# A change to a kernel

A Trainium2 kernel in raw Bass. Each change is traced through the code before it is run; then its result is given, and at the end why.

## The inputs

From the reference program:

~~~python
kernel_name = 'mk_decoder_postln_d1_seqx_r4_5dc5e0'
~~~

The reference program's inputs, by name, type and shape:

~~~text
x: float32 [4, 512, 256]
ctx_512: float32 [4, 512, 128]
L0_attn_emb_weight: float32 [32, 16]
L0_attn_qkv_w: float32 [3072, 256]
L0_attn_o_w: float32 [256, 1024]
L0_xattn_Wk: float32 [256, 256]
L0_xattn_bk: float32 [256]
L0_xattn_Wq: float32 [256, 256]
L0_xattn_bq: float32 [256]
L0_xattn_Wv: float32 [256, 256]
L0_xattn_bv: float32 [256]
L0_xattn_Wck: float32 [128, 256]
L0_xattn_bck: float32 [256]
L0_xattn_Wcq: float32 [256, 256]
L0_xattn_bcq: float32 [256]
L0_xattn_Wcv: float32 [128, 256]
L0_xattn_bcv: float32 [256]
L0_xattn_Wp: float32 [256, 256]
L0_xattn_bp: float32 [256]
L0_ffn_W1: float32 [256, 64]
L0_ffn_b1: float32 [64]
L0_ffn_W2: float32 [64, 8]
L0_ffn_b2: float32 [8]
L0_ffn_Wa: float32 [8, 256, 1024]
L0_ffn_Wb: float32 [8, 1024, 256]
~~~

## The kernel

This version passes the check below. Parts that the changes do not touch are left out, as marked.

~~~python
from contextlib import ExitStack
import numpy as np
import concourse.bass as bass
from concourse import mybir
from concourse.alu_op_type import AluOpType as ALU
ACT = mybir.ActivationFunctionType
AX = mybir.AxisListType
F32, F16, I32 = mybir.dt.float32, mybir.dt.float16, mybir.dt.int32
P = 128
B, S, C, CC = 4, 512, 256, 128
NT = S // P
KC = C // P
H1, D1 = 16, 64
PAIRS = H1 // 2
H2, D2 = 16, 16
G2 = 4
GROUPS = H2 // G2
CG = G2 * D2
BUCKETS, MAX_DIST = 32, 128
BAND = 2 * S - P
LINE = 2 * S
# ... lines 22 to 28 left out
WS = 16.0
QS = WS * WS
MAXROW = 256.0
MASK = 2.0 ** 15
SC1 = D1 ** -0.5
SC2 = D2 ** -0.5
DMA = 16
def semaphores(nc, ctx, phase, names):
    return {n: ctx.enter_context(nc.semaphore(f"{phase}_{n}")) for n in names.split()}
class Transposed:
    def __init__(self, nc, ctx, name, banks, x_acc, ident, halves):
        self.sm = semaphores(nc, ctx, name, "pe hi out")
# ... lines 41 to 43 left out
    def tensor(self, pe, ready, first=0, end=B):
        for n, (b, k) in list(enumerate(self.steps))[first * KC:end * KC]:
            if k == 0:
                ready(pe, b)
            bank = self.banks[n % len(self.banks)]
            if n >= len(self.banks):
                pe.wait_ge(self.sm["out"], n + 1 - len(self.banks))
            for t in range(NT):
                o = (b * NT + t) * C + k * P
                mm = pe.transpose(bank[:, t * P:(t + 1) * P], self.x_acc[:, o:o + P], self.ident[:, :])
            mm.then_inc(self.sm["pe"], 1)
    def scalar(self, act, first=0, end=B):
        for n, (b, k) in list(enumerate(self.steps))[first * KC:end * KC]:
            act.wait_ge(self.sm["pe"], n + 1)
            act.activation(self.hi[:, k, b * S:(b + 1) * S], self.banks[n % len(self.banks)][:, :], ACT.Copy
                           ).then_inc(self.sm["hi"], 1)
    def vector(self, dve, first=0, end=B):
        for n, (b, k) in list(enumerate(self.steps))[first * KC:end * KC]:
            bank, xs = self.banks[n % len(self.banks)], slice(b * S, (b + 1) * S)
            dve.wait_ge(self.sm["hi"], n + 1)
            dve.tensor_tensor(self.lo[:, k, xs], bank[:, :], self.hi[:, k, xs], ALU.subtract).then_inc(self.sm["out"], 1)
# ... lines 65 to 68 left out
        self.sm = semaphores(nc, ctx, name, "stats aggr var root inv shift even odd")
# ... lines 70 to 74 left out
        sm, own = self.sm, range(b * NT, (b + 1) * NT)
# ... lines 76 to 88 left out
        sm, own = self.sm, slice(b * NT, (b + 1) * NT)
# ... lines 90 to 111 left out
class Second:
    def __init__(self, nc, ctx, x_acc):
        self.norm = LayerNorm(nc, ctx, "n1", x_acc)
        self.tri_q, self.identm, self.ident16, self.cx, self.held = (
            ctx.enter_context(nc.sbuf_tensor(f"a2_{n}", shape, F16))
# ... lines 117 to 119 left out
        self.whi, self.wlo = (self.held[:, SPARE + i * W2:SPARE + (i + 1) * W2] for i in range(2))
        self.sm = semaphores(nc, ctx, "a2", "pe_self act_self dve_self pe_cross act_cross dve_cross st_self st_cross moved")
        self.wost = ctx.enter_context(nc.sbuf_tensor("a2_wost", [P, PAIRS, C], F32))
# ... lines 123 to 126 left out
        self.braw, self.bias = (ctx.enter_context(nc.sbuf_tensor(f"a2_{n}", [P, 2 * GROUPS], F32)) for n in ("braw", "bias"))
# ... lines 128 to 130 left out
        mm = pe.matmul(out, w, x, start=first and i == 0, stop=last and i == len(steps) - 1)
# ... lines 132 to 161 left out
def attention_1(nc, io, x_acc, xhi, xlo, ident, second, lines32, lines16, far_lines, halves2):
    with ExitStack() as ctx:
        def sb(n, shape, dt=F32):
            return ctx.enter_context(nc.sbuf_tensor(f"a1_{n}", shape, dt))
        def bank(n):
            return ctx.enter_context(nc.psum_tensor(f"a1_{n}", [P, 512], F32))
        sm = semaphores(nc, ctx, "a1", "x0 x1 x2 x3 w0 w1 w2 w3 near0 near1 "
# ... lines 169 to 175 stand in the diff
        natk = second.natk
        wohi, wolo, wost = sb("wohi", [P, PAIRS, C], F16), sb("wolo", [P, PAIRS, C], F16), second.wost
        ones = sb("ones", [P, 1], F16)
        carrier = sb("carrier", [1, 4])
        near = sb("near", [P, H1, REACH])
        rtile = sb("rtile", [P, 3, 2, BAND], F16)
        nat = [sb(f"nat{p}", [P, 4, S], F16) for p in range(2)]
        q1 = [sb(f"q1{c}", [P, 2, S], F16) for c in range(3)]
        k1 = [sb(f"k1{c}", [P, 2, S], F16) for c in range(3)]
        q2 = [sb(f"q2{c}", [ROWS1, 2, S], F16) for c in range(3)]
        k2 = [sb(f"k2{c}", [ROWS1, 2, S], F16) for c in range(3)]
        v = [sb(f"v{c}", [P, NT, P]) for c in range(3)]
        junk = [sb(f"junk{p}", [P, S], F16) for p in range(2)]
        mx = [sb(f"mx{p}", [P, NT, 2], F16) for p in range(2)]
        pt = sb("pt", [P, RING, S])
        ps = [sb(f"ps{h}", [P, S]) for h in range(2)]
        psh = [sb(f"psh{h}", [P, 2, S], F16) for h in range(2)]
        r = [sb(f"r{p}", [P, 2, NT]) for p in range(2)]
        a16 = [sb(f"a16{p}", [P, 2, S], F16) for p in range(2)]
        part = [sb(f"part{i}", [P, C]) for i in range(4)]
# ... lines 196 to 202 stand in the diff
        flat = pt[:, :, :].rearrange("p a s -> p (a s)")
        CUTS, CUT = 8, 2 * W_UNIT
        w_cuts = [(n % KC, slice(n // KC * CUT, (n // KC + 1) * CUT)) for n in range(CUTS)]
        wst = [flat[:, n * CUT:(n + 1) * CUT] for n in range(CUTS)]
        turned = Transposed(nc, ctx, "t1", bank_e, x_acc, ident, (xhi, xlo))
        norm = second.norm
        W2_CUTS = [slice(i * (W2 // 2), (i + 1) * (W2 // 2)) for i in range(2)]
        w2_raw = wost[:, :, :].rearrange("p a c -> p (a c)")[:, 0:W2 // 2]
        craw = wost[:, :, :].rearrange("p a (t c) -> p (a t) c", c=CC)
        bank_br = [*bank_m, bank_a]
        UNITS = PAIRS * B
        SLOTS = UNITS + 4
        LAST = UNITS - 2
        MOVES = 13
        TURN2, CONTEXT2, SELF2, QUERIES2, KEYS2 = (0, 1), 2, 3, 4, 5
        def out_banks(u, qb):
# ... lines 219 to 224 stand in the diff
        def sync(sp):
            def load_toeplitz(u):
                if u >= 3:
                    sp.wait_ge(sm["dve_b"], 8 * (u - 3) + 8)
                sp.dma_start(rtile[:, u % 3, :, :], bass.AP(lines16.tensor, 2 * (u % PAIRS) * LINE, [[1, P], [LINE, 2], [1, BAND]])
                             ).then_inc(sm[f"rt{u % 3}"], DMA)
            def load_near(pair):
                h = slice(2 * pair, 2 * pair + 2)
                sp.dma_start(near[:, h, :], bass.AP(lines32.tensor, 2 * pair * S + NEAR_AT, [[1, P], [S, 2], [1, REACH]])
# ... lines 234 to 237 left out
            def load_w(n):
                k, cut = w_cuts[n]
                sp.dma_start(wst[n], io["qkv_wT"][k * P:(k + 1) * P, cut]).then_inc(sm[f"w{n // KC}"], DMA)
            def store_first(sp):
                sp.wait_ge(second.sm["dve_self"], 1)
                store_self(sp, second, halves2, 0)
                sp.wait_ge(second.sm["dve_cross"], 1)
# ... lines 245 to 273 stand in the diff
                pair, c, n = u % PAIRS, u % 3, nat[u % 2]
                if u >= 3:
                    sp.wait_ge(sm["pe_s"], 8 * (u - 3) + 8)
                sp.dma_start(q2[c][D1 + 2:ROWS1, :, :], bass.AP(far_lines.tensor, 2 * pair * S, [[H1 * S, 2 * NT], [S, 2], [1, S]])
# ... lines 278 to 290 left out
                if u == 0:
                    sp.dma_start(wost[:, :, :], io["o_wT"].rearrange("(h p) c -> p h c", p=P)).then_inc(sm["wo"], DMA)
                if u + 1 < UNITS:
                    load_toeplitz(u + 1)
                if u + 1 < PAIRS:
                    load_near(u + 1)
# ... lines 297 to 303 stand in the diff
                    sp.dma_start(w2_raw, io["w2"][:, W2_CUTS[1]]).then_inc(sm["w2_in"], DMA)
                if u == 12:
                    sp.wait_ge(sm["w2_lo"], 2)
                    sp.dma_start(craw, io["ctx"].rearrange("b (t p) c -> p (b t) c", p=P)).then_inc(sm["ld_ctx"], DMA)
            store_first(sp)
# ... lines 309 to 327 stand in the diff
                        pe.wait_ge(sm["act_rows"], 2 * u - 2)
                    turned.done(pe, u // PAIRS + 1)
                else:
                    pe.wait_ge(sm["dve_a"], 2 * u + 1)
                o, xs = u % PAIRS * W_UNIT + i * P, slice(u // PAIRS * S, (u // PAIRS + 1) * S)
                steps = [(w, x, k) for k in range(KC) for w, x in ((whi, xhi), (wlo, xhi), (whi, xlo))]
                for n, (w, x, k) in enumerate(steps):
# ... lines 335 to 346 left out
            def maximum(u, qb):
                n = nat[u % 2]
                if qb == 0:
                    pe.wait_ge(sm["act_a"], 2 * u + 2)
                    if u == 0:
                        pe.wait_ge(sm["st_ev"], 11)
# ... lines 353 to 357 left out
            def rows(u):
# ... lines 359 to 362 left out
                if u == 0:
                    pe.wait_ge(sm["ld_id16"], DMA)
# ... lines 365 to 367 left out
            def score(u, j):
# ... lines 369 to 378 left out
                pe.matmul(bank_s[h][:, :], k2[c][:, h, ks], q2[c][:, h, ::-1], start=False, stop=True).then_inc(sm["pe_s"], 1)
# ... lines 380 to 389 left out
            def sums(u):
                if u < UNITS - 1:
                    pe.wait_ge(sm["pool_lo"], 2 * u + 2)
                else:
                    pe.wait_ge(sm["dve_lo"], 2)
# ... lines 395 to 405 left out
                mm.then_inc(sm["pe_sum"], 1)
            def project_out(u, qb):
                n = 4 * u + qb
# ... lines 409 to 415 stand in the diff
                elif n > 4 * LAST + 1:
                    pe.wait_ge(sm["dve_e1"], n - 1 - 4 * LAST)
                elif n > 0:
# ... lines 419 to 421 left out
                for n, (i, w) in enumerate(((0, wohi), (0, wolo), (1, wohi))):
                    for h in range(2):
                        hd = slice(h * D1, (h + 1) * D1)
                        mm = pe.matmul(out_banks(u, qb)[h][:, 0:C], a16[u % 2][hd, i, tok], w[hd, u % PAIRS, :], start=n == 0,
# ... lines 426 to 428 left out
            def bridge(e):
                to = bank_br[e % 3]
# ... lines 431 to 434 left out
                else:
                    pe.wait_ge(sm["dve_br"], e - 2)
# ... lines 437 to 441 left out
                elif e == CONTEXT2:
                    pe.wait_ge(sm["ld_ctx"], DMA)
# ... lines 444 to 448 left out
                else:
                    pe.wait_ge(sm["dve_br"], TURN2[1] + 1)
                    at = [QK_AT + c * GROUPS * P if e == SELF2 else CQ_AT + c * C for c in range(KC)]
                    mm = product(pe, to[:, :], [(second.whi[:, o:o + P], second.wlo[:, o:o + P], xhi[:, c, 0:S], xlo[:, c, 0:S])
                                                for c, o in enumerate(at)])
                mm.then_inc(sm["pe_br"], 1)
            for t in range(SLOTS):
                for i in range(NT):
# ... lines 457 to 459 left out
                    if t < UNITS:
                        if i == 1:
                            proj_qk(t, 0)
                        if i == 2:
# ... lines 464 to 471 stand in the diff
                        rows(t - 2)
                    if i == 0 and 0 <= t - 4 < UNITS:
# ... lines 474 to 479 left out
                    if 0 <= u < UNITS:
                        pv(u, (i + 2) % 4)
# ... lines 482 to 488 stand in the diff
                act.activation(whi[:, k, cut], wst[n], ACT.Copy, scale=WS).then_inc(sm["wsa"], 1)
            def split_wo():
                act.wait_ge(sm["wo"], DMA)
                act.activation(wohi[:, :, :], wost[:, :, :], ACT.Copy, scale=WS).then_inc(sm["woa"], 1)
            def split_w2(n):
                act.wait_ge(sm["w2_in"], DMA * (n + 1))
                act.activation(second.whi[:, W2_CUTS[n]], w2_raw, ACT.Copy, scale=WS).then_inc(sm["w2_hi"], 1)
            def bridge(e):
                frm = bank_br[e % 3][:, :]
                act.wait_ge(sm["pe_br"], e + 1)
                if e in TURN2:
                    act.activation(xhi[:, e - TURN2[0], 0:S], frm, ACT.Copy).then_inc(sm["act_br"], 1)
                elif e == CONTEXT2:
                    act.activation(second.chi[:, 0:S], frm, ACT.Copy).then_inc(sm["act_br"], 1)
                else:
# ... lines 504 to 518 stand in the diff
                    act.wait_ge(sm["pe_b"], 8 * u - 8)
                    act.wait_ge(moved[(u - 2) % 3], MOVES * DMA * ((u - 2) // 3 + 1))
                act.activation(nat[u % 2][:, 2 * i, :], bank_a[:, :], ACT.Copy).then_inc(sm["act_a"], 1)
            def store_v(u):
# ... lines 523 to 525 left out
                act.activation(v[u % 3][:, :, :].rearrange("p a b -> p (a b)"), bank_a[:, :], ACT.Copy).then_inc(sm["act_v"], 1)
            def rows(u):
# ... lines 528 to 530 left out
                for h in range(2):
                    act.activation(q2[u % 3][D1:D1 + 2, h, :], bank_a[0:2, :], ACT.Copy
                                   ).then_inc(sm["act_rows"], 1)
            def exponential(u, j):
                n = 8 * u + j
                if n >= RING:
                    w, jw = divmod(n - RING, 8)
# ... lines 538 to 544 stand in the diff
                act.wait_ge(sm["pool_p"], 6 * u + 5 + h)
                if u > 0:
                    act.wait_ge(sm["pe_sum"], u)
                act.activation(psh[h][:, 0, :], ps[h][:, :], ACT.Copy).then_inc(sm["act_ps"], 1)
            def high_o(u):
# ... lines 550 to 553 left out
                act.activation(a16[u % 2][:, 0, :], bank_o[:, :], ACT.Copy, scale=1 / WS).then_inc(sm["act_o"], 1)
            def weigh(u, qb):
# ... lines 556 to 560 left out
                act.activation(part[n % 4][:, :], bank_e[1][:, 0:C], ACT.Identity, scale=r[u % 2][:, 1, qb:qb + 1]
                               ).then_inc(sm["act_x"], 1)
            for t in range(SLOTS):
                for i in range(NT):
# ... lines 565 to 568 left out
                        exponential(u, (i + 3) % 4 * 2)
                    if t < UNITS:
                        if i > 0 and i < 3:
# ... lines 572 to 585 stand in the diff
                    if 0 <= u < UNITS:
# ... lines 587 to 592 stand in the diff
                        split_w2(t // 10)
                    if (t, i) == (34, 0):
                        norm.root(act, 0)
                    if (t, i) == (34, 1):
                        norm.odd(act, 0)
# ... lines 598 to 612 stand in the diff
                                         ).then_inc(sm["w2_lo"], 1)
            def bridge(e):
                frm = bank_br[e % 3][:, :]
                dve.wait_ge(sm["act_br"], e + 1)
                if e in TURN2:
                    k = e - TURN2[0]
                    dve.tensor_tensor(xlo[:, k, 0:S], frm, xhi[:, k, 0:S], ALU.subtract).then_inc(sm["dve_br"], 1)
                elif e == CONTEXT2:
                    dve.tensor_tensor(second.clo[:, 0:S], frm, second.chi[:, 0:S], ALU.subtract).then_inc(sm["dve_br"], 1)
                else:
                    to, o = {SELF2: (second.nat, 0), QUERIES2: (second.natc, GROUPS), KEYS2: (natk, GROUPS + GROUPS // 2)}[e]
                    dve.scalar_tensor_tensor(to[:, 1, :], frm, second.bias[:, o:o + 1], to[:, 0, :], ALU.add, ALU.subtract
                                             ).then_inc(second.sm["dve_self" if e == SELF2 else "dve_cross"], 1)
# ... lines 626 to 637 stand in the diff
                dve.tensor_tensor(n[:, 2 * i + 1, :], bank_a[:, :], n[:, 2 * i, :], ALU.subtract).then_inc(sm["dve_a"], 1)
            def maximum(u, qb):
                if qb == 0 and u > 1:
# ... lines 641 to 649 left out
            def add_bias(u, j):
# ... lines 651 to 655 left out
                dve.tensor_tensor(bank_s[h][:, first:end], bank_s[h][:, first:end],
                                  near[:, u % PAIRS * 2 + h, at:at + end - first], ALU.add).then_inc(sm["dve_s"], 1)
# ... lines 658 to 666 left out
            def add_out(u, qb):
# ... lines 668 to 671 left out
                if u > LAST:
                    dve.wait_ge(sm["dve_e1"], 4 * (u - 1 - LAST) + qb + 1)
                o = (u // PAIRS * NT + qb) * C
                dve.scalar_tensor_tensor(x_acc[:, o:o + C], out_banks(u, qb)[0][:, 0:C], r[u % 2][:, 0, qb:qb + 1], x_acc[:, o:o + C],
                                         ALU.mult, ALU.add).then_inc(sm["dve_x"], 1)
                if u >= LAST:
                    dve.wait_ge(sm["pe_e1"], 4 * u + qb + 1)
                    dve.wait_ge(sm["dve_x"], 4 * u + qb + 1)
                    dve.scalar_tensor_tensor(x_acc[:, o:o + C], out_banks(u, qb)[1][:, 0:C], r[u % 2][:, 1, qb:qb + 1], x_acc[:, o:o + C],
                                             ALU.mult, ALU.add).then_inc(sm["dve_e1"], 1)
            for t in range(SLOTS):
                for i in range(NT):
                    u = t - 2 if i > 0 else t - 3
                    if i == 2 and 0 <= t - 3 < UNITS:
                        low_o(t - 3)
                    if 0 <= u < UNITS:
# ... lines 688 to 701 stand in the diff
                        invert(t - 4)
                    if 0 <= t - 1 < UNITS:
                        maximum(t - 1, i)
# ... lines 705 to 708 left out
                    if t == 11 and i == 1:
                        dve.wait_ge(sm["cst2"], 3 * DMA)
                        dve.tensor_scalar(second.bias[:, :], second.braw[:, :], WS, None, ALU.mult).then_inc(sm["bias"], 1)
# ... lines 712 to 721 left out
        def gpsimd(pool):
            pool.memset(ones[:, :], WS).then_inc(sm["ones"], 1)
# ... lines 724 to 733 left out
            def low_sum(u, h):
                pool.wait_ge(sm["act_ps"], 2 * u + h + 1)
                pool.tensor_tensor(psh[h][:, 1, :], ps[h][:, :], psh[h][:, 0, :], ALU.subtract).then_inc(sm["pool_lo"], 1)
            def add_out(u, qb):
                n = 4 * u + qb
                pool.wait_ge(sm["act_x"], n + 1)
# ... lines 740 to 745 stand in the diff
                    if 0 <= u < LAST:
                        add_out(u, (i + 3) % 4)
                    if i == 3 and 0 <= t - 2 < UNITS:
# ... lines 749 to 760 left out
def attention_2_and_experts(nc, io, x_acc, xhi, xlo, ident, second, halves2, out):
    with ExitStack() as ctx:
        def sb(n, shape, dt=F32):
            return ctx.enter_context(nc.sbuf_tensor(f"a2_{n}", shape, dt))
        def bank(n):
            return ctx.enter_context(nc.psum_tensor(f"a2_{n}", [P, 512], F32))
        def halves(buffer, first, shape):
            return buffer.bitcast(F16)[:, first:first + shape]
        sm = semaphores(nc, ctx, "a2", "pe_f act_f dve_f row pe_b dve_b dve_n pe_rows act_rows pe_s act_s pool_sel pe_o act_o pe_t dve_r "
                                       "dve_y pool_y ld_out vb cst fixed cleared added")
        sm.update(second.sm)
        ps = semaphores(nc, ctx, "post", "pe_y act_y pe_w dve_w stats aggr var root inv scaled pe_x act_x total dve_lo")
# ... lines 773 to 776 left out
        whi, wlo, chi, clo, bias = second.whi, second.wlo, second.chi, second.clo, second.bias
# ... lines 778 to 796 left out
        bank_m, bank_s = ([bank(f"{n}{i}") for i in range(3)] for n in "ms")
        bank_a, bank_o = bank("a"), bank("o")
# ... lines 799 to 816 left out
        HALF = KC * FF
# ... lines 818 to 846 left out
        CUTS = 4
        CUT = 2 * HALF // CUTS
# ... lines 849 to 885 left out
        before = dict(zip(uses[1:], uses))
# ... lines 887 to 892 left out
        def sync(sp):
# ... lines 894 to 929 left out
            for u in range(UNITS_E):
# ... lines 931 to 935 left out
                if u >= 2:
                    sp.wait_ge(ex["lo"], CUTS * (u - 1))
# ... lines 938 to 948 left out
        def tensor(pe):
            def make(n):
                b, part = fill(n)
                to = bank_s[n % 3]
# ... lines 953 to 1099 left out
            def upward(u, f):
                c3, b = u % TOPK, u // TOPK
                if f == 0:
                    pe.wait_ge(ex["lo"], CUTS * u + CUTS // 2)
                    if u % TOPK == 0:
                        pe.wait_ge(ps["dve_lo"], KC * (b + 1))
# ... lines 1106 to 1117 left out
            def downward(u, t, part):
                c3, tok = u % TOPK, slice(t * P, (t + 1) * P)
                if t == 0 and part == 0:
                    pe.wait_ge(ex["lo"], CUTS * u + CUTS)
# ... lines 1122 to 1178 left out
            for slot in SLOTS:
                for n in range(ROUNDS):
# ... lines 1181 to 1197 left out
                    if (slot, n) == (4, 4):
                        pe.wait_ge(ps["dve_lo"], KC * LAST - 1)
                        turn_x(LAST, 0, bank_a)
                    if (slot, n) == (4, 5):
                        pe.wait_ge(ps["dve_lo"], KC * LAST)
                        turn_x(LAST, 1, bank_o)
                    if (slot, n) == (4, 8):
                        pe.wait_ge(ps["dve_lo"], KC * B)
# ... lines 1206 to 1213 left out
        def scalar(act):
# ... lines 1215 to 1217 left out
            def make(n):
                b, part = fill(n)
                frm, xs = bank_s[n % 3], slice(b * S, (b + 1) * S)
# ... lines 1221 to 1223 left out
                elif part < 3:
                    act.activation(xhi[:, part - 1, xs], frm[:, :], ACT.Copy).then_inc(sm["act_f"], 1)
# ... lines 1226 to 1235 left out
            def high_cross(u):
# ... lines 1237 to 1240 left out
                act.activation(natc[:, 0, :], bank_a[:, :], ACT.Identity, bias=bias[:, o:o + 1]).then_inc(sm["act_cross"], 1)
            def rows(u):
# ... lines 1243 to 1245 left out
                act.activation(hr[:, :], bank_a[0:2 * G2, :], ACT.Copy).then_inc(sm["act_rows"], 1)
# ... lines 1247 to 1254 left out
            def out_of_bank(u, x):
# ... lines 1256 to 1258 left out
                act.activation(osb[x][:, :], bank_o[:, :], ACT.Copy).then_inc(sm["act_o"], 1)
            def turned_y(b, c, frm):
# ... lines 1261 to 1267 left out
                act.activation(yts[b][:, c, :], frm[:, :], ACT.Identity, bias=vb[:, c:c + 1]).then_inc(ps["act_y"], 1)
            def root_y(b, count=1):
                own_t = slice(b * NT, (b + count) * NT)
                act.wait_ge(ps["var"], b + count)
                act.activation(pr3[:, 1, own_t], pr3[:, 0, own_t], ACT.Sqrt, scale=0.25).then_inc(ps["root"], count)
            def turned_x(b, c, frm):
                act.wait_ge(ps["pe_x"], KC * b + c + 1)
                act.activation(xhi[:, c, b * S:(b + 1) * S], frm[:, :], ACT.Copy, scale=0.5).then_inc(ps["act_x"], 1)
            def route(r, part, frm):
# ... lines 1277 to 1281 left out
                elif part == 1:
# ... lines 1283 to 1285 left out
                    act.activation(ht[0:RH, 0:n], frm[0:RH, 16:16 + n], ACT.Tanh, bias=b1[:, :]).then_inc(rt["act"], 1)
                else:
                    act.wait_ge(rt["v"], STEPS * r + 2)
                    act.activation(p[0:n, :], frm[0:n, 32:32 + E], ACT.Exp, bias=top[0:n, 1:2]).then_inc(rt["act"], 1)
            def split(u, c):
# ... lines 1291 to 1301 left out
                act.activation(ewhi[c3][:, part], raw[i][:, part], ACT.Copy, scale=WS).then_inc(ex["hi"], 1)
            def gelu(u, f):
# ... lines 1304 to 1308 left out
                act.activation(h[f % 4], up[f % 4][:, :], ACT.Gelu_apprx_tanh, scale=1 / WS).then_inc(ex["act_h"], 1)
            def high(u, f):
                act.wait_ge(ex["act_h"], FT * u + f + 1)
                act.activation(hh[u % 2][:, f, :], h[f % 4], ACT.Copy).then_inc(ex["hh"], 1)
# ... lines 1313 to 1383 left out
        def vector(dve):
            dve.memset(bank_o[:, :], 0.0).then_inc(sm["cleared"], 1)
            dve.memset(ht[RH:RH + 1, :], 1.0).then_inc(rt["one"], 1)
            def make(n):
                b, part = fill(n)
                frm, xs = bank_s[n % 3], slice(b * S, (b + 1) * S)
                if part < 3:
                    hi, lo = (chi[:, xs], clo[:, xs]) if part == 0 else (xhi[:, part - 1, xs], xlo[:, part - 1, xs])
                    dve.wait_ge(sm["act_f"], n + 1)
                    dve.tensor_tensor(lo, frm[:, :], hi, ALU.subtract).then_inc(sm["dve_f"], 1)
            def low_self(u):
                dve.wait_ge(sm["act_self"], u)
                dve.scalar_tensor_tensor(nat[:, 1, :], bank_a[:, :], bias[:, u % GROUPS:u % GROUPS + 1], nat[:, 0, :],
                                         ALU.add, ALU.subtract).then_inc(sm["dve_self"], 1)
            def low_cross(u):
                dve.wait_ge(sm["act_cross"], u - 1)
                o = cross_bias(u)
                dve.scalar_tensor_tensor(natc[:, 1, :], bank_a[:, :], bias[:, o:o + 1], natc[:, 0, :],
                                         ALU.add, ALU.subtract).then_inc(sm["dve_cross"], 1)
            def maximum(u, i):
# ... lines 1404 to 1407 left out
                for h in range(2):
                    j, to = 32 * u + 2 * i + h, h * G2 + pair * 2 + x
# ... lines 1410 to 1412 left out
            def negative(u):
# ... lines 1414 to 1416 left out
                dve.tensor_scalar(mx16[:, :, :], mx[u % 2][:, :, :], -1 / MAXROW, None, ALU.mult).then_inc(sm["dve_n"], 1)
            def weigh(u, x):
# ... lines 1419 to 1424 left out
                dve.tensor_tensor(ys[x][:, :, :], back[:, :, 0:D2], r[x][:, :].unsqueeze(2).to_broadcast([P, NT * G2, D2]),
                                  ALU.mult).then_inc(sm["dve_y"], 1)
            def add_y(b, i, frm):
# ... lines 1428 to 1430 left out
                dve.tensor_tensor(x_acc[:, o:o + 2 * C], frm[:, :], x_acc[:, o:o + 2 * C], ALU.add).then_inc(ps["dve_w"], 1)
# ... lines 1432 to 1450 left out
            def low_x(b, c, frm):
                xs = slice(b * S, (b + 1) * S)
                dve.wait_ge(ps["act_x"], KC * b + c + 1)
                dve.tensor_reduce(totals[:, c, b:b + 1], frm[:, :], AX.X, ALU.add).then_inc(ps["total"], 1)
                dve.scalar_tensor_tensor(xlo[:, c, xs], frm[:, :], 0.5, xhi[:, c, xs], ALU.mult, ALU.subtract
                                         ).then_inc(ps["dve_lo"], 1)
# ... lines 1457 to 1495 left out
            def split_first(c):
# ... lines 1497 to 1502 left out
                dve.tensor_scalar(ewhi[0][:, part], raw[0][:, part], WS, None, ALU.mult).then_inc(ex["first"], 1)
# ... lines 1504 to 1506 left out
            def split(u, c):
                c3, part = u % TOPK, slice(c * CUT, (c + 1) * CUT)
                dve.wait_ge(ex["hi"], CUTS * (u - 1) + c + 1)
                dve.scalar_tensor_tensor(ewlo[c3][:, part], raw[u % 2][:, part], WS, ewhi[c3][:, part], ALU.mult, ALU.subtract
                                         ).then_inc(ex["lo"], 1)
            def low(u, f):
                dve.wait_ge(ex["hh"], FT * u + f + 1)
                dve.tensor_tensor(hl[u % 2][:, f, :], h[f % 4], hh[u % 2][:, f, :], ALU.subtract).then_inc(ex["hl"], 1)
# ... lines 1515 to 1668 left out
def decoder_layer(nc, io, out):
    nc.disable_value_cache = True
    lines32 = nc.dram_tensor("lines32", (H1, S), F32, kind="Internal").ap()
    lines16 = nc.dram_tensor("lines16", (H1, LINE), F16, kind="Internal").ap()
    far_lines = nc.dram_tensor("far_lines", (NT, 2, H1, S), F16, kind="Internal").ap()
    halves2 = nc.dram_tensor("halves2", (B * GROUPS, 2, P, 2 * S), F16, kind="Internal").ap()
    with ExitStack() as ctx:
        x_acc = ctx.enter_context(nc.sbuf_tensor("x_acc", [P, B * NT * C], F32))
        ident = ctx.enter_context(nc.sbuf_tensor("ident", [P, P], F32))
        with ExitStack() as halves:
            xhi = halves.enter_context(nc.sbuf_tensor("xhi", [P, KC, B * S], F16))
            xlo = halves.enter_context(nc.sbuf_tensor("xlo", [P, KC, B * S], F16))
            second = Second(nc, halves, x_acc)
            attention_1(nc, io, x_acc, xhi, xlo, ident, second, lines32, lines16, far_lines, halves2)
            attention_2_and_experts(nc, io, x_acc, xhi, xlo, ident, second, halves2, out)
def bucket_lines():
    offset = np.arange(LINE) - (S - 1)
    half, exact = BUCKETS // 2, BUCKETS // 4
    far = np.abs(offset)
    coeff = (half - exact) / np.log(MAX_DIST / exact)
# ... lines 1689 to 1695 stand in the diff
    blocks = []
    for kb in range(NT):
        first, last = kb * P - (FAR1 - 1), kb * P + P - 1 + FAR1 - 1
        blocks.append(np.where(q < first, hot[:, LINE - 2:LINE - 1], np.where(q > last, hot[:, 0:1], 0)))
    return np.concatenate([rev, hot[:, S // 2:S // 2 + S]] + blocks, 1)
def layouts(inp):
    f = np.float32
    g = {k: np.asarray(v) for k, v in inp.items()}
    io = {"x": g["x"], "ctx": g["ctx_512"], "emb": g["L0_attn_emb_weight"],
          "qkv_wT": g["L0_attn_qkv_w"].reshape(3, PAIRS, P, C).transpose(3, 1, 0, 2).reshape(C, -1), "o_wT": g["L0_attn_o_w"].T}
# ... lines 1706 to 1709 left out
    for kb in range(NT):
# ... lines 1711 to 1729 left out
        io[n] = np.concatenate([m.reshape(2, P // 2, P).transpose(1, 0, 2)] * 2)
# ... lines 1731 to 1746 left out
    io = {k: nc.dram_tensor(f"in_{k}", a.shape, mybir.dt.from_np(a.dtype), kind="ExternalInput").ap()
          for k, a in arrays.items()}
# ... lines 1749 to 1752 left out
~~~

## The check

Each version is built for the chip and then run in the instruction-level simulator with its race detector on. The run must end, and the outputs must be finite and agree with the reference within bounds. A version can fail by a data race, a semaphore race, a deadlock, NaN or inf, wrong values, a read of memory that it has not written, or a refusal by the build. The simulator fills memory that was never written with NaN and refuses most reads of bytes that still belong to an earlier tile.

## Change 1, to the kernel above

~~~diff
--- before.py
+++ after.py
@@ -169,7 +169,7 @@
                                        "rt0 rt1 rt2 ld_id ld_bias st_pe st_ev st_r st_l st_f wo cst wsa wsb woa wob ones "
                                        "pe_a act_a act_v dve_a moved0 moved1 moved2 pe_b dve_b pe_rows act_rows pe_s dve_s act_s pool_p act_ps "
                                        "pool_lo pe_sum dve_r pe_o act_o dve_o pe_e0 pe_e1 dve_x act_x pool_x "
-                                       "cst2 w2_in w2_hi w2_lo ld_ctx bias pe_br act_br dve_br dve_e1 dve_lo ld_id16")
+                                       "emb ld_emb wsp cst2 w2_in w2_hi w2_lo ld_ctx bias pe_br act_br dve_br dve_e1 dve_lo ld_id16")
         moved = [sm[f"moved{c}"] for c in range(3)]
         W_UNIT, RING = 3 * P, 12
         whi, wlo = sb("whi", [P, KC, PAIRS * W_UNIT], F16), second.early.rearrange("p (k w) -> p k w", k=KC)
@@ -196,7 +196,12 @@
         bank_a, bank_o = bank("a"), bank("o")
         bank_s, bank_m, bank_e = ([bank(f"{n}{i}") for i in range(2)] for n in "sme")
         scratch = near[:, :, :].rearrange("p h c -> p (h c)")
-        emb, hot = scratch[0:BUCKETS, 0:H1], scratch[0:BUCKETS, H1:H1 + 7 * S]
+        emb, rest = scratch[0:BUCKETS, 0:H1], scratch[0:BUCKETS, H1:2 * H1]
+        emb16 = scratch[0:BUCKETS, 2 * H1:4 * H1].bitcast(F16).rearrange("p (n h) -> p n h", h=H1)
+        hot = scratch[0:BUCKETS, 4 * H1:4 * H1 + 7 * S // 2].bitcast(F16)
+        bank_l = [*bank_s, *bank_m, *bank_s, bank_m[0]]
+        LINE_PARTS = [(0,), (0,), (0, 1, 2)] + NT * [(0, 1)]
+        OWN_CUTS = 2
         line_r = psh[0][0:H1, :, :].rearrange("p a s -> p (a s)")
         line_near = ps[0][0:H1, :]
         far_st = wost[:, :, :].rearrange("p a c -> p (a c)").bitcast(F16)[0:H1, :].rearrange("p (k i s) -> p k i s", k=NT, i=2)
@@ -219,6 +224,8 @@
             return bank_s if u >= LAST and qb % 2 == 1 else bank_e
         def bridge_at(t, i):
             return {(34, 3): (*TURN2, CONTEXT2), (35, 0): (SELF2,), (35, 1): (QUERIES2,), (35, 2): (KEYS2,)}.get((t, i), ())
+        def turned_at(t, i):
+            return {(0, 3): 1, (2, 0): 2, (3, 0): 3}.get((t, i))
         def near_columns(kb):
             first = S - 1 - (kb * P + P - 1 + FAR1 - 1)
             return max(first, 0), min(first + REACH, S), max(-first, 0)
@@ -245,29 +252,32 @@
                 store_cross(sp, second, halves2, 0, second.natc)
                 sp.wait_ge(second.sm["dve_cross"], 2)
                 store_cross(sp, second, halves2, 1, second.natk)
+            sp.dma_start(emb, io["emb"]).then_inc(sm["ld_emb"], DMA)
+            sp.dma_start(hot, io["buckets"]).then_inc(sm["ld_bias"], DMA)
             sp.dma_start(ident[:, :], io["ident"]).then_inc(sm["ld_id"], DMA)
             load_x(0)
             load_w(0)
             load_w(1)
-            sp.dma_start(emb, io["emb"]).then_inc(sm["ld_bias"], DMA)
-            sp.dma_start(hot, io["buckets"]).then_inc(sm["ld_bias"], DMA)
             for c in range(3):
                 sp.dma_start(k2[c][D1:ROWS1, :, :], io["select1"]).then_inc(sm["cst"], DMA)
             sp.dma_start(second.ident16[:, :], io["ident16"]).then_inc(sm["ld_id16"], DMA)
+            sp.wait_ge(sm["st_ev"], 2)
+            sp.dma_start(lines16, line_r).then_inc(sm["st_r"], DMA)
+            load_w(2)
+            sp.wait_ge(sm["st_ev"], 3)
+            sp.dma_start(lines32, line_near).then_inc(sm["st_l"], DMA)
+            load_w(3)
+            sp.wait_ge(sm["st_r"], DMA)
+            load_toeplitz(0)
             for b in range(1, B):
                 load_x(b)
-                load_w(2 * b)
-                load_w(2 * b + 1)
-            sp.wait_ge(sm["st_ev"], 2)
-            sp.dma_start(lines16, line_r).then_inc(sm["st_r"], DMA)
-            sp.wait_ge(sm["st_ev"], 3)
-            sp.dma_start(lines32, line_near).then_inc(sm["st_l"], DMA)
+                if b > 1:
+                    load_w(2 * b)
+                    load_w(2 * b + 1)
             sp.wait_ge(sm["st_ev"], 11)
             sp.dma_start(far_lines.rearrange("k i h s -> h k i s"), far_st).then_inc(sm["st_f"], DMA)
             sp.wait_ge(sm["st_pe"], 7)
-            sp.wait_ge(sm["st_r"], DMA)
             sp.wait_ge(sm["st_l"], DMA)
-            load_toeplitz(0)
             load_near(0)
             sp.wait_ge(sm["st_f"], DMA)
             for u in range(UNITS):
@@ -297,7 +307,7 @@
                 if u == 4:
                     for dst, name in ((second.tri_q[:, :, :], "tri_q"), (second.identm[:, :, :], "identm"), (second.braw[:, :], "b2")):
                         sp.dma_start(dst, io[name]).then_inc(sm["cst2"], DMA)
-                    sp.wait_ge(sm["wob"], 1)
+                    sp.wait_ge(sm["wob"], 2)
                     sp.dma_start(w2_raw, io["w2"][:, W2_CUTS[0]]).then_inc(sm["w2_in"], DMA)
                 if u == 8:
                     sp.wait_ge(sm["w2_lo"], 1)
@@ -309,19 +319,28 @@
         def x_ready(engine, b):
             engine.wait_ge(sm[f"x{b}"], DMA)
         def tensor(pe):
+            def line(i):
+                pe.wait_ge(sm["emb"], 1 if i < 2 else 4)
+                if i == 0:
+                    pe.wait_ge(sm["ld_bias"], DMA)
+                if i > 3:
+                    pe.wait_ge(sm["st_ev"], i - 3)
+                for n in LINE_PARTS[i]:
+                    mm = pe.matmul(bank_l[i][0:H1, :], emb16[:, n, :], hot[:, i * S:(i + 1) * S], start=n == 0,
+                                   stop=n == LINE_PARTS[i][-1])
+                mm.then_inc(sm["st_pe"], 1)
+            line(0)
+            line(1)
             pe.wait_ge(sm["ld_id"], DMA)
             turned.tensor(pe, x_ready, 0, 1)
-            pe.wait_ge(sm["ld_bias"], 2 * DMA)
-            for i, to in enumerate((*bank_s, bank_a, *bank_m, *bank_s)):
-                if i > 4:
-                    pe.wait_ge(sm["st_ev"], i - 4)
-                pe.matmul(to[0:H1, :], emb, hot[:, i * S:(i + 1) * S], start=True, stop=True).then_inc(sm["st_pe"], 1)
+            line(2)
             turned.done(pe, 1)
             def proj_qk(u, i):
                 if i == 0:
-                    pe.wait_ge(sm["wsb"], min(2 * (u % PAIRS // 2) + 2 if u < PAIRS else CUTS, CUTS))
-                    if u == 0:
-                        pe.wait_ge(sm["st_ev"], 3)
+                    if u < OWN_CUTS:
+                        pe.wait_ge(sm["wsb"], OWN_CUTS)
+                    elif u < PAIRS:
+                        pe.wait_ge(sm["wsp"], 2 * (u // 2 * KC))
                     if u == 1:
                         pe.wait_ge(sm["act_v"], 1)
                     if u > 1:
@@ -409,7 +428,7 @@
                 if qb == 0:
                     pe.wait_ge(sm["dve_o"], u + 1)
                     if u == 0:
-                        pe.wait_ge(sm["wob"], 1)
+                        pe.wait_ge(sm["wob"], 2)
                     pe.wait_ge(sm["dve_r"], u + 1)
                 if n == 4 * LAST + 1:
                     pe.wait_ge(sm["act_s"], 8 * UNITS)
@@ -464,8 +483,13 @@
                             proj_qk(t, 1)
                         if i == 3:
                             proj_v(t)
-                    if t < B - 1 and i == 0:
-                        turned.tensor(pe, x_ready, t + 1, t + 2)
+                    if t == 0 and i > 0:
+                        line(i + 2)
+                    if (t, i) == (0, 3):
+                        line(6)
+                    b = turned_at(t, i)
+                    if b is not None:
+                        turned.tensor(pe, x_ready, b, b + 1)
                     if 0 <= u < UNITS:
                         score(u, (i + 3) % 4 * 2 + 1)
                     if i == 0 and 0 <= t - 2 < UNITS:
@@ -482,7 +506,6 @@
                     for e in bridge_at(t, i):
                         bridge(e)
         def scalar(act):
-            turned.scalar(act, 0, 1)
             def split_w(n):
                 k, cut = w_cuts[n]
                 act.wait_ge(sm[f"w{n // KC}"], KC * DMA)
@@ -504,15 +527,24 @@
                     act.wait_ge(sm["pe_a"], 3 * UNITS)
                     to, o = {SELF2: (second.nat, 0), QUERIES2: (second.natc, GROUPS), KEYS2: (natk, GROUPS + GROUPS // 2)}[e]
                     act.activation(to[:, 0, :], frm, ACT.Identity, bias=second.bias[:, o:o + 1]).then_inc(sm["act_br"], 1)
+            def line(i):
+                act.wait_ge(sm["st_pe"], i + 1)
+                to = (line_r[:, 0:S], line_r[:, S:], line_near)[i]
+                act.activation(to, bank_l[i][0:H1, :], ACT.Copy).then_inc(sm["st_ev"], 1)
+            def far_line(kb):
+                act.wait_ge(sm["st_pe"], kb + 4)
+                act.wait_ge(sm["st_ev"], 2 * kb + 3)
+                act.activation(far_st[:, kb, 0, :], bank_l[3 + kb][0:H1, :], ACT.Copy).then_inc(sm["st_ev"], 1)
+            act.wait_ge(sm["ld_emb"], DMA)
+            act.activation(emb16[:, 0, :], emb, ACT.Copy, scale=QS / SC1).then_inc(sm["emb"], 1)
+            act.wait_ge(sm["emb"], 2)
+            act.activation(emb16[:, 1, :], rest, ACT.Copy).then_inc(sm["emb"], 1)
+            line(0)
+            line(1)
+            turned.scalar(act, 0, 1)
+            line(2)
             split_w(0)
             split_w(1)
-            for i, (to, frm) in enumerate(((line_r[:, 0:S], bank_s[0]), (line_r[:, S:], bank_s[1]), (line_near, bank_a))):
-                act.wait_ge(sm["st_pe"], i + 1)
-                act.activation(to, frm[0:H1, :], ACT.Copy).then_inc(sm["st_ev"], 1)
-            for kb in range(NT):
-                act.wait_ge(sm["st_pe"], kb + 4)
-                act.activation(far_st[:, kb, 0, :], (*bank_m, *bank_s)[kb][0:H1, :], ACT.Copy).then_inc(sm["st_ev"], 1)
-                act.wait_ge(sm["st_ev"], 2 * kb + 5)
             def evacuate(u, i):
                 act.wait_ge(sm["pe_a"], 3 * u + 1 + i)
                 if i == 0 and u > 1:
@@ -538,7 +570,10 @@
                     act.wait_ge(sm["pe_o"], 4 * w + jw // 2 + 1)
                     act.wait_ge(sm["pool_p"], 6 * w + 2 * (max(jw // 2, 1) - 1) + jw % 2 + 1)
                 else:
-                    act.wait_ge(sm["wsb"], (n * S + S - 1) // CUT + 1)
+                    cuts = (n * S + S - 1) // CUT + 1
+                    act.wait_ge(sm["wsb"], min(cuts, OWN_CUTS))
+                    if cuts > OWN_CUTS:
+                        act.wait_ge(sm["wsp"], 2 * (cuts - OWN_CUTS))
                 act.wait_ge(sm["dve_s"], n + 1)
                 act.activation(pt[:, n % RING, ::-1], bank_s[j % 2][:, :], ACT.Exp, scale=SC1 / QS).then_inc(sm["act_s"], 1)
             def high_sum(u, h):
@@ -572,14 +607,15 @@
                             evacuate(t, i - 1)
                         if i == 3:
                             store_v(t)
-                    if t < B - 1:
-                        if i == 0:
-                            turned.scalar(act, t + 1, t + 2)
-                        if i == 1:
-                            split_w(2 * t + 2)
-                            split_w(2 * t + 3)
-                    if t == 2 and i == 2:
-                        split_wo()
+                    if t == 0 and i > 0:
+                        far_line(i - 1)
+                    if (t, i) == (0, 3):
+                        far_line(3)
+                    b = turned_at(t, i)
+                    if b is not None:
+                        turned.scalar(act, b, b + 1)
+                    for n in {(0, 3): (2, 3), (1, 1): (4, 5), (1, 2): (6, 7)}.get((t, i), ()):
+                        split_w(n)
                     if i == 2 and 0 <= t - 3 < UNITS:
                         high_sum(t - 3, 0)
                         high_sum(t - 3, 1)
@@ -587,6 +623,8 @@
                         exponential(u, (i + 3) % 4 * 2 + 1)
                     if i == 0 and 0 <= t - 2 < UNITS:
                         rows(t - 2)
+                    if (t, i) == (2, 0):
+                        split_wo()
                     if 0 <= t - 4 < LAST:
                         weigh(t - 4, i)
                     if t in (6, 10) and i == 1:
@@ -598,15 +636,10 @@
                     for e in bridge_at(t, i):
                         bridge(e)
         def vector(dve):
-            turned.vector(dve, 0, 1)
             def split_w(n):
                 k, cut = w_cuts[n]
                 dve.wait_ge(sm["wsa"], n + 1)
                 dve.scalar_tensor_tensor(wlo[:, k, cut], wst[n], WS, whi[:, k, cut], ALU.mult, ALU.subtract).then_inc(sm["wsb"], 1)
-            def split_wo():
-                dve.wait_ge(sm["woa"], 1)
-                dve.scalar_tensor_tensor(wolo[:, :, :], wost[:, :, :], WS, wohi[:, :, :], ALU.mult, ALU.subtract
-                                         ).then_inc(sm["wob"], 1)
             def split_w2(n):
                 dve.wait_ge(sm["w2_hi"], n + 1)
                 dve.scalar_tensor_tensor(second.wlo[:, W2_CUTS[n]], w2_raw, WS, second.whi[:, W2_CUTS[n]], ALU.mult, ALU.subtract
@@ -626,12 +659,17 @@
             def low_sum(h):
                 dve.wait_ge(sm["act_ps"], 2 * UNITS - 1 + h)
                 dve.tensor_tensor(psh[h][:, 1, :], ps[h][:, :], psh[h][:, 0, :], ALU.subtract).then_inc(sm["dve_lo"], 1)
+            def far_line(kb):
+                dve.wait_ge(sm["st_ev"], 2 * kb + 4)
+                dve.tensor_tensor(far_st[:, kb, 1, :], bank_l[3 + kb][0:H1, :], far_st[:, kb, 0, :], ALU.subtract
+                                  ).then_inc(sm["st_ev"], 1)
+            dve.wait_ge(sm["emb"], 1)
+            dve.scalar_tensor_tensor(rest, emb, QS / SC1, emb16[:, 0, :], ALU.mult, ALU.subtract).then_inc(sm["emb"], 1)
+            dve.wait_ge(sm["emb"], 3)
+            dve.tensor_tensor(emb16[:, 2, :], rest, emb16[:, 1, :], ALU.subtract).then_inc(sm["emb"], 1)
+            turned.vector(dve, 0, 1)
             split_w(0)
             split_w(1)
-            for kb in range(NT):
-                dve.wait_ge(sm["st_ev"], 2 * kb + 4)
-                dve.tensor_tensor(far_st[:, kb, 1, :], (*bank_m, *bank_s)[kb][0:H1, :], far_st[:, kb, 0, :], ALU.subtract
-                                  ).then_inc(sm["st_ev"], 1)
             def low(u, i):
                 n = nat[u % 2]
                 dve.wait_ge(sm["act_a"], 2 * u + 1 + i)
@@ -688,14 +726,13 @@
                         add_bias(u, (i + 3) % 4 * 2)
                     if t < UNITS and 0 < i < 3:
                         low(t, i - 1)
-                    if t < B - 1:
-                        if i == 0:
-                            turned.vector(dve, t + 1, t + 2)
-                        if i == 1:
-                            split_w(2 * t + 2)
-                            split_w(2 * t + 3)
-                    if t == 2 and i == 2:
-                        split_wo()
+                    if t == 0 and i > 0:
+                        far_line(i - 1)
+                    if (t, i) == (0, 3):
+                        far_line(3)
+                    b = turned_at(t, i)
+                    if b is not None:
+                        turned.vector(dve, b, b + 1)
                     if 0 <= u < UNITS:
                         add_bias(u, (i + 3) % 4 * 2 + 1)
                     if i == 0 and 0 <= t - 4 < UNITS:
@@ -740,6 +777,21 @@
                 pool.wait_ge(sm["dve_x"], n + 1)
                 o = (u // PAIRS * NT + qb) * C
                 pool.tensor_tensor(x_acc[:, o:o + C], x_acc[:, o:o + C], part[n % 4][:, :], ALU.add).then_inc(sm["pool_x"], 1)
+            def split_w(n):
+                k, cut = w_cuts[n]
+                m = 2 * (n - OWN_CUTS)
+                pool.wait_ge(sm["wsa"], n + 1)
+                pool.tensor_scalar(wst[n], wst[n], WS, None, ALU.mult).then_inc(sm["wsp"], 1)
+                pool.wait_ge(sm["wsp"], m + 1)
+                pool.tensor_tensor(wlo[:, k, cut], wst[n], whi[:, k, cut], ALU.subtract).then_inc(sm["wsp"], 1)
+            def split_wo():
+                pool.wait_ge(sm["woa"], 1)
+                pool.tensor_scalar(wost[:, :, :], wost[:, :, :], WS, None, ALU.mult).then_inc(sm["wob"], 1)
+                pool.wait_ge(sm["wob"], 1)
+                pool.tensor_tensor(wolo[:, :, :], wost[:, :, :], wohi[:, :, :], ALU.subtract).then_inc(sm["wob"], 1)
+            for n in range(OWN_CUTS, CUTS):
+                split_w(n)
+            split_wo()
             for t in range(SLOTS + 1):
                 for i in range(NT):
                     u = t - 4 if i > 0 else t - 5
@@ -1689,7 +1741,7 @@
     distant = exact + (np.log(np.maximum(far, 1).astype(np.float32) / np.float32(exact)) * np.float32(coeff)).astype(np.int32)
     bucket = np.where(offset > 0, half, 0) + np.where(far < exact, far, np.minimum(distant, half - 1))
     assert all(len(set(bucket[(offset * sign >= FAR1) & (far < S)])) == 1 for sign in (-1, 1))
-    hot = (bucket[None, :] == np.arange(BUCKETS)[:, None]).astype(np.float32) * np.float32(QS / SC1)
+    hot = (bucket[None, :] == np.arange(BUCKETS)[:, None]).astype(np.float16)
     rev = np.zeros_like(hot)
     rev[:, :LINE - 1] = hot[:, :LINE - 1][:, ::-1]
     q = np.arange(S)
~~~

### Trace

1. Inventory, in diff order.
- Semaphores: `emb`, `ld_emb`, `wsp` are added.
- Scratch in `near`: `emb`, `rest`, `emb16` (bitcast F16), `hot` now F16; `bank_l`, `LINE_PARTS`, `OWN_CUTS = 2`.
- `turned_at` is a new schedule for the transposes of b = 1, 2, 3.
- sync: `emb` and `hot` load first; line stores and `load_toeplitz(0)` move earlier; `load_w` is reordered; the w2 wait is on `wob` 2.
- tensor: `line(i)` replaces the seven-matmul loop; `proj_qk` waits on `wsb` or `wsp` and loses `st_ev` 3; `project_out` waits on `wob` 2; lines 3 to 6 run inside slot 0.
- scalar: emb splits, `line`, `far_line`, moved splits, and new waits in `exponential`.
- vector: emb residuals, `far_line`; cuts 2 to 7 and `split_wo` leave.
- gpsimd: `split_w` for cuts 2 to 7 and `split_wo`, two instructions each.
- Host: `hot` is float16 without the factor.

2. Scratch layout, in fp32 columns. `emb` is 0:16, `rest` 16:32, `emb16` 32:64 (64 halves, so n = 4, three used), `hot` 64:1856 (3584 halves = 7*512). The old layout reached 3600, so it fits and nothing overlaps.

3. The emb chain. ACT waits `ld_emb` 16, writes `emb16[:,0]`, emb = 1. DVE waits 1, writes `rest`, 2. ACT waits 2, writes `emb16[:,1]`, 3. DVE waits 3, writes `emb16[:,2]`, 4. Each increment depends on the one before, so no wait can be met by another one. PE takes 1 for lines 0 and 1, which read part 0 only, and 4 for line 2. Every part has a writer before its reader.

4. Are the values the same? QS/SC1 = 256*8 = 2048, a power of two. Line 2 sums three halves of 11 bits, enough for an fp32 value. Far lines use two parts, and their result is stored as two halves anyway. Lines 0 and 1 use the fp16 head, which is what the old store into F16 `line_r` rounded to. The one-hot is exact in fp16. `zeros_like` keeps float16, and `np.where` with scalar 0 keeps it too. Both matmul operands are fp16 on partitions 0 to 31. Lines 1731 to 1746 are left out, so whether the array conversion keeps float16 is not visible; `ident16` and `select1` reach F16 tiles through the same sync queue.

5. PSUM for the lines: `bank_l` = s0, s1, m0, m1, s0, s1, m0. Line 4 waits st_ev 1 (line 0 evacuated), line 5 waits 2, line 6 waits 3. Line 3 has m1 fresh. Each group starts with part 0, `start=n == 0`, and nothing else is open in its bank. Later owners: `maximum(0, 0)` on PE waits st_ev 11, so m0 and m1 are drained; scores start in slot 2, behind that wait on PE.

6. st_ev counting. ACT lines give 1, 2, 3. `far_line(0)`: ACT waits 3 and gives 4; DVE waits 4 and gives 5. kb = 3: ACT waits 9, gives 10; DVE gives 11. The increments form a strict chain. Sync waits 2, 3 and 11 are each exact.

7. Does the dropped st_ev 3 in `proj_qk` expose a bank? It guarded `bank_a`, which held line 2. Line 2 now goes to m0, and `bank_a` has no line. Removal is harmless.

8. Start-up order. PE: line 0, line 1, transpose b = 0 (two banks, no out wait), line 2. ACT: emb, line 0, line 1, `turned.scalar`, line 2, splits 0 and 1. DVE: emb, `turned.vector`, splits. Nothing crosses. Slot 0: PE qk(0,0), line 3; qk(0,1), line 4; v, lines 5 and 6, transpose 1. ACT: evacuate, far 0; evacuate, far 1; store, far 2, far 3, turned 1, splits 2 and 3. DVE has low, far in the same pattern. Every wait points backwards.

9. Sync against those. `load_w(2)` and `load_w(3)` go out after st_ev 2 and 3, which need only the preamble. x1, x2, w4, w5, x3, w6, w7 go out before the st_ev 11 wait. ACT needs w1 at (0,3) and w2, w3 at (1,1), (1,2). `load_toeplitz(0)` reads `lines16` after st_r 16. `load_near(0)` overwrites the scratch after st_pe 7, which implies emb 4 and all reads of `hot`. No loop.

10. Weight coverage: w_cuts 0 and 1 hold both k of pairs 0 and 1, so wsb 2 serves u = 0, 1. u = 2: wsp 2*(1*2) = 4, cuts 2 and 3. u = 4: 8. u = 6: 12, the last value. Pool waits m+1 between its two instructions: n = 2 waits 1, n = 5 waits 7, n = 7 waits 11. The Trainium skill's GPSIMD page warns that consecutive Pool instructions are no barrier between cores; here the semaphore wait stands anyway. wsa n+1 puts the in-place scaling after ACT's read.

11. `wst` shares bytes with `pt`, 8*768 = 12*512. `exponential` n = 0: cuts 1, wsb 1. n = 2: 1535//768+1 = 2, wsb 2. n = 3: cuts 3, wsp 2, after cut 2 is finished. n = 11: cuts 8, wsp 12. Right at both ends. Cuts 6 and 7 are split on ACT at (1,2), before the first exponential at (2,1).

12. Could Pool block the ring? It must pass `woa` 1 before its loop. ACT gives it at (2,0), after `rows(0)` and before any exponential. `wo` is issued by sync in u = 0; lines 278 to 290 are left out, but the visible need is unit 0's projections, from slot 0, and rows precede `split_wo` on ACT. st_f is waited before `wost` is overwritten, which protects `far_st`.

13. `wob`: Pool scales in place (1), waits 1, subtracts (2). PE and the w2 load both wait 2, so `w2_raw` cannot land on bytes still read.

14. Transpose b = 3 now sits at (3,0) and uses `bank_e`. `project_out(0, 0)` waits `dve_o` 1 from `low_o(0)` at (3,2) on DVE, behind `turned.vector(3)` at (3,0). The Trainium skill gives VectorE a strict FIFO queue, and `x_acc` of batch 0 is all that early output adds touch. Batches 2 and 3 are needed at u = 16 and 24.

15. Operands: Pool touches SBUF only; DVE's `far_line` has one PSUM input; new fp16 writes go to SBUF. Three more semaphores is little growth, though the total cannot be formed.

16. Weighing: no fault was found. The riskiest new access is Pool's in-place scaling of `wst` under later `pt` writes, closed by `act.wait_ge(sm["wsp"], 2 * (cuts - OWN_CUTS))`. What remains is the unseen host conversion and the sync lines of unit 0. The forecast is a pass.

Verdict before the run: it passes the check (chance of passing: 82 in 100).

### Result

The version passed the check. It also gave the right result on a Trainium2 chip.

## Why change 1 passed

A near version failed with a data race:

~~~text
RaceCondition: Single-core race (core 0)
READ(a1_pt) without proper synchronization with prior op WRITE(a1_pt) which is Pool instruction #7, but this READ is only synchronized with Pool instructions through #4.
Prior Instruction I-10144 :  PL TensorScalarPtr wait:S[a1_wsa]>=3 out=[dt.float32@a1_pt_set+1536:[[6144, 128], [1, 768]]] in=[dt.float32@a1_pt_set+1536:[[6144, 128], [1, 768]], 16] op0=AluOpType.mult reverse0=False op1=AluOpType.bypass reverse1=False apply_transpose=False is_tensor_scalar_addr=False is_scalar_tensor_tensor=False is_tensor_tensor_scan=False negate_second_output=False  update:S[a1_wsp]++1
[cut]
~~~

From that version to this one:

~~~diff
--- before.py
+++ after.py
@@ -615,7 +615,6 @@
                     if b is not None:
                         turned.scalar(act, b, b + 1)
-                    if (t, i) in ((0, 3), (1, 1), (1, 2)):
-                        split_w(2 * (t + i) - (2 if t > 0 else 4))
-                        split_w(2 * (t + i) - (1 if t > 0 else 3))
+                    for n in {(0, 3): (2, 3), (1, 1): (4, 5), (1, 2): (6, 7)}.get((t, i), ()):
+                        split_w(n)
                     if i == 2 and 0 <= t - 3 < UNITS:
                         high_sum(t - 3, 0)
~~~

Cuts 2 to 7 can most easily break. Pool now scales each one in place with `pool.tensor_scalar(wst[n], wst[n], WS, None, ALU.mult)`, so ACT must have finished its only read of that cut. Pool's guard, `pool.wait_ge(sm["wsa"], n + 1)`, is only a count. It means "cut n is read" only if ACT splits 0 to 7 once each, in order. `{(0, 3): (2, 3), (1, 1): (4, 5), (1, 2): (6, 7)}` ensures that: the increment for cut n is number n + 1. This rule comes from the code.

The near version computed the cuts: (0,3) gave 2, 3; (1,1) gave 2*2-2 = 2 and 3 again; (1,2) gave 4, 5. Cuts 6 and 7 were never split. The message's Pool write waits for `a1_wsa` >= 3 and starts at `a1_pt` +1536 = 2*768, which is `wst[2]`. The third increment, from the split at (0,3), releases it. The unordered READ is most likely ACT's second `split_w(2)` at (1,1), which waits only for the load; the printed message does not name the reader. What the near version would do on a chip was not run.

Elsewhere, `wsp` holds the later `pt` writes back until Pool is done with the cut.

The trace in hindsight. The forecast was right. Step 10 decided it: "wsa n+1 puts the in-place scaling after ACT's read". That holds only while each cut is split once and in order. Steps 8, 9 and 11 place w1 at (0,3), w2 and w3 at (1,1) and (1,2), and cuts 6 and 7 at (1,2), but no step runs the dictionary as a sequence against the count, which is where the near version failed. Step 4 left the host array conversion open, and step 12 the unprinted sync lines of unit 0; the simulator pass and the right result on the chip settle that neither breaks this version. Step 11 places the first exponential at (2,1) although ACT's line setting `u` is left out.

To carry over. When work on numbered pieces moves to another engine that overwrites its source in place behind a counting semaphore, list the producer's piece numbers trip by trip and check that each occurs once and in the order the count assumes.
